# A change to a kernel

A Trainium2 kernel in raw Bass. Each change is traced through the code before it is run; then its result is given, and at the end why.

## The inputs

From the reference program:

~~~python
kernel_name = 'mk_adj_ffn_d2_adj_r2_0c82df'
~~~

The reference program's inputs, by name, type and shape:

~~~text
x: float32 [8, 1024, 128]
adj: int32 [8, 1024, 1024]
L0_gnn_W: float32 [256, 128]
L0_gnn_b: float32 [128]
L0_ffn_Wg: float32 [128, 8]
L0_ffn_bg: float32 [8]
L0_ffn_W1: float32 [8, 128, 512]
L0_ffn_b1: float32 [8, 512]
L0_ffn_W2: float32 [8, 512, 128]
L0_ffn_b2: float32 [8, 128]
L1_gnn_Wq: float32 [128, 128]
L1_gnn_Wk: float32 [128, 128]
L1_gnn_Wv: float32 [128, 128]
L1_gnn_Wo: float32 [128, 128]
L1_gnn_bo: float32 [128]
L1_ffn_router_w1: float32 [128, 64]
L1_ffn_router_b1: float32 [64]
L1_ffn_router_w2: float32 [64, 6]
L1_ffn_router_b2: float32 [6]
L1_ffn_expert_w1: float32 [6, 128, 128]
L1_ffn_expert_b1: float32 [6, 128]
L1_ffn_expert_w2: float32 [6, 128, 128]
L1_ffn_expert_b2: float32 [6, 128]
L1_ffn_expert_w3: float32 [6, 128, 128]
L1_ffn_expert_b3: float32 [6, 128]
~~~

## The kernel

This version passes the check below. Parts that the changes do not touch are left out, as marked.

~~~python
from contextlib import ExitStack
import concourse.bass as bass
from concourse import mybir
F32 = mybir.dt.float32
BF16 = mybir.dt.bfloat16
F16 = mybir.dt.float16
U8 = mybir.dt.uint8
I32 = mybir.dt.int32
U32 = mybir.dt.uint32
ALU = mybir.AluOpType
ACT = mybir.ActivationFunctionType
AX = mybir.AxisListType
GRAPHS, NODES, C = 8, 1024, 128
P = 128
TILES = NODES // P
HALF = 512
HTILES = HALF // P
SLOTS = 25
TOP = 32
ROUNDS = TOP // 8
ROWS = NODES + 1
E0, HID0 = 8, 512
HC = HID0 // P
E1, RH = 6, 64
EP = 8
HEADS, D = 8, 16
PARTS = 3
PAIRS = 6
QPART = [0, 1, 0, 1, 2, 0]
KPART = [0, 0, 1, 1, 0, 2]
SROWS = PAIRS * D
GH = 4
BIG = float(2 ** 30)
LOWEST = -3.0e38
EPS = 1e-5
ORDER0 = [(hf, e) for hf in range(2) for e in range(E0)]
FINDS_EARLY = 12
ORDER1 = [(hf, e) for hf in range(2) for e in range(E1)]
AHEAD = 2
UNITS_LATE = 4
def spread(main, extra):
    s, done = [], 0
    for n, step in enumerate(main):
        s.append(step)
        upto = (n + 1) * len(extra) // len(main)
        s += extra[done:upto]
        done = upto
    return s + extra[done:]
def schedule(att, unit, near, load):
# ... lines 50 to 52 left out
            scores.append(("mask", t))
            if t + 1 < TILES:
                scores.append(("load_mask", t + 1))
            scores += [("s", t, h) for h in range(HEADS)]
    finds = []
    if near:
        for t in range(AHEAD, TILES):
            finds += [("find", t, 0), ("find", t, 1)]
            if t + 2 < TILES:
                finds.insert(len(finds) - 1, ("load_adj", t + 2))
            finds.append(("pmax", t - AHEAD))
        finds += [("pmax", t) for t in range(TILES - AHEAD, TILES - 1)]
    def experts0(mine):
        s = []
        for k in range(len(mine) + 1):
            if k < len(mine):
                s += [("up0", mine[k], c) for c in range(HC)]
            if k > 0:
                s += [("down0", mine[k - 1], tt) for tt in range(HTILES)] + [("acc0", mine[k - 1])]
        return s
# ... lines 73 to 134 left out
    chain = []
# ... lines 136 to 146 left out
        chain += [("t0",)]
    if load:
        chain += [("next_adj", 0), ("next_adj", 1)]
    if unit:
        chain += [("v",), ("next_mask",)]
    if load:
        chain += [("load_x",), ("find", 0, 0)]
    if near:
        chain += [("cha", 0)]
    if load:
        chain += [("find", 0, 1)]
    if near:
        chain += [("chb", 0), ("chc", 0)]
    if load:
        chain += [("lnv", 0), ("ln", 0), ("store_x",), ("find", 1, 0), ("find", 1, 1)]
    experts1 = []
    if att:
        n1 = len(ORDER1)
        for k in range(n1 + 3):
            if k < n1:
                experts1.append(("u1", k))
# ... lines 168 to 179 left out
def signals(step):
    k = step[0]
    H = lambda *key: [("H", key, 1)]
    Y = lambda *key: [("Y", key, 1)]
# ... lines 184 to 200 left out
        return [(f"adj{step[1] % 2}", step, 16)]
    if k in ("load_mask", "next_mask"):
        return [("adjm", step, 16)]
    if k == "mask":
        return [("adjmf", step, 1)]
    if k == "find":
        return [("adjf", step, 1)] if step[2] == 0 else [("idx", step, 1)]
    if k == "pmax":
        return [(f"gat{step[1] % 2}", step, 16 * SLOTS), ("gf", step, 1), ("aggr", step, 1)]
    if k == "qT":
        return H("ta", 0) + H("ta", 1) + H("tq", 0) + H("tq", 1)
    if k == "qk":
        i = step[1]
        return (H("qk", i, 0) + H("qk", i, 1) + [("q1", ("q1", i, 0), 1), ("q1", ("q1", i, 1), 1),
                ("parts", step, 1), ("pd", step, 16), ("stack", step, 16 * PAIRS)])
# ... lines 216 to 252 left out
BANKS = {"A": 2, "H": 2, "Y": 2}
# ... lines 254 to 260 left out
        for step in self.steps:
# ... lines 262 to 274 left out
    def after(self, times):
        if times > 1:
            assert all((self.ring[n] - self.start["ring"].get(n, 0)) % BANKS[n] == 0 for n in self.ring)
        end = {n: self.start.get(n, 0) + times * c for n, c in self.count.items()}
        return {**self.start, **end, "ring": self.ring}
def graph_kernel(nc, x, adj, gW, gb, Wg, bg, W1, b1, W2, b2, Wq, Wk, Wv, Wo, bo,
                 rw1, rb1, rw2, rb2, ew1, eb1, ew2, eb2, ew3, eb3, out):
    ctx = ExitStack()
    with ctx:
        def sb(name, shape, dt=F32):
            return ctx.enter_context(nc.sbuf_tensor(name, shape, dt))
        def sem(name):
            return ctx.enter_context(nc.semaphore(name))
        table = nc.dram_tensor("table", (ROWS, C), F32, kind="Internal").ap()
        parts_dram = nc.dram_tensor("parts_dram", (2, PARTS, P, NODES), BF16, kind="Internal").ap()
# ... lines 290 to 302 left out
        EB1, EB2, RB1 = E0 * HC, E0 * HC + E1, E0 * HC + 2 * E1
        bias_diag = sb("bias_diag", [2 * TILES * EP, HTILES, C])
        ident = sb("ident", [P, P])
        identb = sb("identb", [P, P], BF16)
        countdown = sb("countdown", [P, NODES], F16)
        eidx = sb("eidx", [P, TILES, EP])
        pool_pad = sb("pool_pad", [1, 4])
        dve_pad = sb("dve_pad", [1, 4])
        xn0 = sb("xn0", [P, TILES, C])
        adj_sb = sb("adj_sb", [P, 2, NODES], I32)
        score = sb("score", [P, NODES], F16)
        top = sb("top", [P, 2, TOP])
        slot_idx = sb("slot_idx", [P, TILES, SLOTS], U32)
        floor = sb("floor", [P, TILES])
        keeps = [sb(f"keep{i}", [P, TILES]) for i in range(3)]
        G = sb("G", [P, 2, SLOTS, C])
        agg = sb("agg", [P, TILES, C])
        res_b = sb("res_b", [P, TILES, C])
        res_n = sb("res_n", [P, TILES, C])
        xn = sb("xn", [P, TILES, C])
        XT = sb("XT", [P, NODES])
        XT2 = sb("XT2", [P, NODES])
        XB = sb("XB", [P, NODES])
# ... lines 326 to 342 left out
        WT = sb("WT", [2 * TILES * EP, P])
# ... lines 344 to 346 left out
        HB = sb("HB", [P, 2, HC, HALF])
# ... lines 348 to 350 left out
        QS = sb("QS", [P, HEADS, NODES], BF16)
        KS = sb("KS", [P, HEADS, NODES], BF16)
        VS = sb("VS", [P, TILES, HEADS * (D + 1) + 32 - (D + 1)])
        VH = VS[:, :, 0:HEADS * (D + 1)].rearrange("p t (h e) -> p t h e", e=D + 1)
        parts = sb("parts", [P, PARTS, NODES], BF16)
        junk = parts[:, 0, :]
        MX = sb("MX", [P, HEADS, TILES])
# ... lines 358 to 363 left out
        XF = mask[:, 0:2, :].rearrange("p a n -> p (a n)").bitcast(F32)
        XQ = HB[:, 1, 0:2, :].rearrange("p a (t c) -> p (a t) c", c=C)
        rest = tmp
        CT = tmp
        ctxn = xn[:, 0:HTILES, :]
        ring_banks = {
            "A": [ctx.enter_context(nc.psum_tensor(f"PA{i}", [P, NODES], F32)) for i in range(2)],
            "H": [ctx.enter_context(nc.psum_tensor(f"PH{i}", [P, HALF], F32)) for i in range(2)],
            "Y": [ctx.enter_context(nc.psum_tensor(f"PY{i}", [P, HALF], F32)) for i in range(2)],
        }
        full = {f"{n}{i}": sem(f"psum_{n}{i}_full") for n, r in ring_banks.items() for i in range(len(r))}
        free = {f"{n}{i}": sem(f"psum_{n}{i}_free") for n, r in ring_banks.items() for i in range(len(r))}
        s_w = sem("weights_loaded")
        s_const = sem("constants_made")
        s_ident = sem("identity_zeroed")
        s_btp = sem("bias_transposed")
        s_bt = sem("bias_columns_copied")
        S = {name: sem(words) for name, words in {
            "var": "variance_ready", "sq": "deviation_ready", "xn0": "normed_input_ready",
            "xn": "normed_ready", "x1": "gnn_done", "xin": "x_loaded",
            "took": "residual_taken", "resx": "residual_loaded", "tab": "table_stored",
            "adj0": "adjacency_loaded0", "adj1": "adjacency_loaded1", "adjf": "adjacency_used",
            "adjm": "mask_adjacency_loaded", "adjmf": "mask_adjacency_used",
            "idx": "slot_indices_ready", "gat0": "neighbours_fetched0", "gat1": "neighbours_fetched1",
            "gf": "neighbours_used", "aggr": "aggregate_ready", "q1": "first_part_ready",
            "parts": "parts_ready", "pd": "parts_stored", "stack": "stacks_loaded",
            "dl": "router_input_ready", "ed": "router_exp_ready", "wts": "expert_weights_ready",
            "mp": "max_parts_ready", "ms": "max_rows_stacked", "out": "stored"}.items()}
        state = {n: 1 for n in free} | {"out": 16, "ring": {}}
        passes = []
        for g in range(-3, GRAPHS):
# ... lines 395 to 400 left out
        def over_passes(eng, body):
            for g, ps in passes:
                if g == 0:
                    with eng.Fori(0, GRAPHS - 3) as b:
                        body(ps, b, b)
                else:
                    body(ps, 0, g)
        def reached(ps, turn, name, key=None):
            here = ps.place[name, key] if key is not None else 0
            return turn * ps.count.get(name, 0) + (ps.start.get(name, 0) + here)
        def at(ps, turn, name, key=None):
            return S[name], reached(ps, turn, name, key)
        def psum(ps, key):
            return ring_banks[ps.bank[key][0]][int(ps.bank[key][1])]
        def ring_place(ps, turn, key):
            name = ps.bank[key]
            return name, turn * ps.count[name] + (ps.start[name] + ps.place["bank", key])
        def is_free(ps, turn, key):
            name, v = ring_place(ps, turn, key)
            return free[name], v - 1
        def is_taken(ps, turn, key):
            name, v = ring_place(ps, turn, key)
            return free[name], v
        def is_full(ps, turn, key):
            name, v = ring_place(ps, turn, key)
            return full[name], v - 1
        def filled(ps, key):
            return full[ps.bank[key]], 1
        def emptied(ps, key):
            return free[ps.bank[key]], 1
# ... lines 431 to 437 left out
        def held_by(eng, pad, pool=False):
            if pool:
                eng.tensor_tensor(pad[0:1, 0:1], pad[0:1, 1:2], pad[0:1, 2:3], ALU.add)
                eng.drain()
            else:
                eng.memset(pad[0:1, 0:1], 0.0)
# ... lines 444 to 463 left out
        N_LOADS = 16 * (len(loads) + len(late_loads))
        N_CONST = 6
        @block.sync
        def _(sp):
            sp.wait_ge(s_const, N_CONST)
            sp.dma_start(table[NODES:ROWS, :], zrows).then_inc(S["out"], 16)
            def body(ps, turn, b):
                for step in ps.steps:
                    kind = step[0]
                    if kind == "load_x":
                        if ps.near:
                            sp.wait_ge(*is_taken(ps, turn, ("xn", 1)))
                        sp.dma_start(xn0[:, :, :], x_v[b + 3, :, :, :]).then_inc(S["xin"], 16)
                    elif kind == "load_w":
                        for dst, src in loads + late_loads:
                            sp.dma_start(dst, src).then_inc(s_w, 16)
                    elif kind == "load_res":
                        if ps.unit:
                            sp.wait_ge(*at(ps, turn, "took", ("take",)))
                        sp.dma_start(res_n[:, :, :], x_v[b + 2, :, :, :]).then_inc(S["resx"], 16)
                    elif kind == "store_x":
                        sp.wait_ge(*at(ps, turn, "xn0", ("ln", 0)))
                        sp.dma_start(table[0:NODES, :].rearrange("(t p) c -> p t c", p=P),
                                     xn0[:, :, :]).then_inc(S["tab"], 16)
                    elif kind == "load_adj":
                        t = step[1]
                        sp.wait_ge(*at(ps, turn, "adjf", ("find", t - 2, 0) if t - 2 >= AHEAD else None))
                        sp.dma_start(adj_sb[:, t % 2, :], adj_v[b + 2, t, :, :]).then_inc(S[f"adj{t % 2}"], 16)
                    elif kind == "next_adj":
                        t = step[1]
                        if ps.near:
                            sp.wait_ge(*at(ps, turn, "adjf", ("find", TILES - 2 + t, 0)))
                        sp.dma_start(adj_sb[:, t, :], adj_v[b + 3, t, :, :]).then_inc(S[f"adj{t}"], 16)
                    elif kind == "load_mask":
                        t = step[1]
                        sp.wait_ge(*at(ps, turn, "adjmf", ("mask", t - 1)))
                        sp.dma_start(adjm[:, :], adj_v[b, t, :, :]).then_inc(S["adjm"], 16)
                    elif kind == "next_mask":
                        if ps.att:
                            sp.wait_ge(*at(ps, turn, "adjmf", ("mask", TILES - 1)))
                        sp.dma_start(adjm[:, :], adj_v[b + 1, 0, :, :]).then_inc(S["adjm"], 16)
                    elif kind == "qk":
                        i = step[1]
                        sp.wait_ge(*at(ps, turn, "parts", step))
                        sp.dma_start(parts_dram[i, :, :, :].rearrange("k p n -> p k n"),
                                     parts[:, :, :]).then_inc(S["pd"], 16)
                        sp.wait_ge(*at(ps, turn, "pd", step))
                        stack, which = ((QS, QPART), (KS, KPART))[i]
                        for j, k in enumerate(which):
                            sp.dma_start(stack[D * j:D * j + D, :, :],
                                         parts_v[i, k, :, :, :]).then_inc(S["stack"], 16)
                    elif kind == "mT":
                        sp.wait_ge(*is_taken(ps, turn, ("mT", 1)))
                        for k in range(PARTS):
                            sp.dma_start(QS[SROWS + k:SROWS + k + 1, :, :].rearrange("o h n -> o (h n)"),
                                         mT[0:HEADS * TILES, k, :]).then_inc(S["ms"], 16)
                    elif kind == "store":
                        sp.wait_ge(*is_taken(ps, turn, ("y1", len(ORDER1) - 1)))
                        sp.dma_start(out_v[b, :, :, :], res_f).then_inc(S["out"], 16)
            over_passes(sp, body)
            sp.wait_ge(S["out"], 16 * GRAPHS + 16)
        @block.gpsimd
        def _(pool):
            pool.memset(ident[:, :], 0.0).then_inc(s_ident, 1)
            pool.memset(identb[:, :], 0.0).then_inc(s_ident, 1)
            pool.memset(pool_pad[:, :], 0.0).then_inc(s_ident, 1)
            pool.memset(tmp[:, 0:2 * P], 0.0).then_inc(s_const, 1)
            pool.memset(bias_diag[:, :, :], 0.0).then_inc(s_const, 1)
            pool.iota(countdown[:, :], pattern=[[-1, NODES]], base=NODES, channel_multiplier=0,
                      allow_small_or_imprecise_dtypes=True).then_inc(s_const, 1)
            pool.iota(eidx[:, :, :], pattern=[[0, TILES], [1, EP]], base=0, channel_multiplier=0,
                      allow_small_or_imprecise_dtypes=True).then_inc(s_const, 1)
            pool.wait_ge(s_ident, 3)
            for m in (ident, identb):
                pool.affine_select(out=m[:, :], in_=m[:, :], compare_op=ALU.not_equal, fill=1.0,
                                   base=0, pattern=[[-1, P]], channel_multiplier=1).then_inc(s_const, 1)
            pool.wait_ge(s_const, N_CONST)
            pool.wait_ge(S["out"], 16)
            def body(ps, turn, b):
                if ps.near:
                    pool.wait_ge(*at(ps, turn, "tab"))
                    for t in range(TILES):
                        pool.wait_ge(*at(ps, turn, "idx", ("find", t, 1) if t >= AHEAD else None))
                        held_by(pool, pool_pad, True)
                        if t >= 2:
                            pool.wait_ge(*at(ps, turn, "gf", ("pmax", t - 2)))
                            held_by(pool, pool_pad, True)
                        for s in range(SLOTS):
                            pool.indirect_dma_start(
                                G[:, t % 2, s, :], None, table,
                                bass.IndirectOffsetOnAxis(slot_idx[:, t, s:s + 1], axis=0),
                                bounds_check=ROWS - 1, oob_is_err=False).then_inc(S[f"gat{t % 2}"], 16)
            over_passes(pool, body)
        @block.vector
        def _(dve):
            def settle(ins):
                dve.drain()
                return ins
            def moments(ps, turn, i):
                if i == 0:
                    dve.wait_ge(*at(ps, turn, "xin", ("load_x",)))
                src = (xn0, res_n, res_b, res_b)[i]
                for t in range(TILES):
                    dve.bn_stats(st[:, t, :], src[:, t, :])
                dve.drain()
                for t in range(TILES):
                    dve.bn_aggr(mv[:, t, :], st[:, t, :])
                dve.drain()
                settle(dve.tensor_scalar(sd[:, :], mv[:, :, 1], EPS, None, ALU.add).then_inc(S["var"], 1))
            def norm(ps, turn, step):
                i = step[1]
# ... lines 575 to 586 left out
                if i == 2:
                    dve.drain()
                    for t in range(TILES):
                        ins = dve.tensor_scalar(XQ[:, t, :], xn[:, t, :], keeps[1][:, t:t + 1], None, ALU.mult)
                ins.then_inc(S["xn0" if i == 0 else "xn"], 1)
                dve.drain()
            def find(ps, turn, t, part):
                tp = top[:, t % 2, :]
                if part == 0:
                    dve.wait_ge(*at(ps, turn, f"adj{t % 2}", ("load_adj" if t >= AHEAD else "next_adj", t)))
                    settle(dve.scalar_tensor_tensor(out=score[:, :], in0=adj_sb[:, t % 2, :], scalar=0,
                                                    in1=countdown[:, :], op0=ALU.not_equal,
                                                    op1=ALU.mult).then_inc(S["adjf"], 1))
                for r in (range(0, 2) if part == 0 else range(2, ROUNDS)):
                    settle(dve.max(tp[:, 8 * r:8 * r + 8], score[:, :]))
                    if r < ROUNDS - 1:
                        settle(dve.match_replace(score[:, :], tp[:, 8 * r:8 * r + 8], score[:, :], 0.0))
                if part == 1:
                    dve.tensor_scalar(slot_idx[:, t, :], tp[:, 0:SLOTS], -1.0, float(NODES),
                                      ALU.mult, ALU.add).then_inc(S["idx"], 1)
                    dve.tensor_scalar(keeps[2][:, t:t + 1], tp[:, 0:1], 0.0, None, ALU.is_gt)
                    settle(dve.tensor_scalar(floor[:, t:t + 1], tp[:, SLOTS:SLOTS + 1], 0.0, LOWEST,
                                             ALU.is_gt, ALU.mult))
            def pool_max(ps, turn, t):
                dve.wait_ge(*at(ps, turn, f"gat{t % 2}", ("pmax", t)))
                settle(dve.tensor_reduce(out=agg[:, t, :], in_=G[:, t % 2, :, :].rearrange("p s c -> p c s"),
                                         axis=AX.X, op=ALU.max).then_inc(S["gf"], 1))
                settle(dve.tensor_scalar(agg[:, t, :], agg[:, t, :], floor[:, t:t + 1], None,
                                         ALU.max).then_inc(S["aggr"], 1))
            def gnn_add(ps, turn):
                dve.wait_ge(*at(ps, turn, "resx", ("load_res",)))
                held_by(dve, dve_pad)
                for hf in range(2):
                    key = ("gnn", hf)
                    dve.wait_ge(*is_full(ps, turn, key))
                    y = psum(ps, key)[:, :].rearrange("p (t c) -> p t c", c=C)
                    tm = tmp[:, :].rearrange("p (t c) -> p t c", c=C)
                    ins = dve.tensor_tensor(tm, y, gb_b[:, :].unsqueeze(1).to_broadcast([P, HTILES, C]), ALU.add)
                    ins.then_inc(*emptied(ps, key))
                    dve.drain()
                    ins = dve.scalar_tensor_tensor(out=res_n[:, htiles[hf], :], in0=tm, scalar=0.0,
                                                   in1=res_n[:, htiles[hf], :], op0=ALU.max, op1=ALU.add)
                    if hf == 1:
                        ins.then_inc(S["x1"], 1)
                    dve.drain()
            def two_best(ps, turn, step):
                layer = step[1]
                if layer == 0:
                    dve.wait_ge(*is_full(ps, turn, ("lg0",)))
                    ins = dve.tensor_tensor(lg[:, :, 0:E0],
                                            psum(ps, ("lg0",))[:, 0:TILES * E0].rearrange("p (t e) -> p t e", e=E0),
                                            bg_b[:, :].unsqueeze(1).to_broadcast([P, TILES, E0]), ALU.add)
                    ins.then_inc(*emptied(ps, ("lg0",)))
                    dve.drain()
                    values = lg
                else:
                    dve.wait_ge(*is_full(ps, turn, ("lg1",)))
                    ins = dve.tensor_tensor(lg[:, :, 0:E1],
                                            psum(ps, ("lg1",))[:, 0:TILES * E1].rearrange("p (t e) -> p t e", e=E1),
# ... lines 646 to 670 left out
            def weigh(ps, turn, step):
                layer = step[1]
                dve.wait_ge(*at(ps, turn, "ed", ("cha", layer)))
                settle(dve.tensor_scalar(w1st[:, :], ed[:, :], 1.0, None, ALU.add))
                settle(dve.reciprocal(w1st[:, :], w1st[:, :]))
                settle(dve.tensor_tensor(w2nd[:, :], ed[:, :], w1st[:, :], ALU.mult))
                for i, w in enumerate((w1st, w2nd)):
                    dve.tensor_tensor(pick[:, i, :, :], pick[:, i, :, :],
                                      w[:, :].unsqueeze(2).to_broadcast([P, TILES, EP]), ALU.mult)
                dve.drain()
                settle(dve.tensor_tensor(wts[layer][:, layer * TILES:(layer + 1) * TILES, :], pick[:, 0, :, :], pick[:, 1, :, :],
                                         ALU.add).then_inc(S["wts"], 1))
# ... lines 683 to 697 left out
            def combine(ps, turn, layer, i):
                hf, e = (ORDER0, ORDER1)[layer][i]
                res = (res_n, res_f)[layer]
                key = (f"y{layer}", i)
                dve.wait_ge(*is_full(ps, turn, key))
                for tt in range(HTILES):
                    t = hf * HTILES + tt
                    ins = dve.scalar_tensor_tensor(out=res[:, t, :], in0=psum(ps, key)[:, tt * C:(tt + 1) * C],
                                                   scalar=wts[layer][:, layer * TILES + t, e:e + 1], in1=res[:, t, :],
                                                   op0=ALU.mult, op1=ALU.add)
                ins.then_inc(*emptied(ps, key))
                dve.drain()
            def split_parts(ps, turn, i):
                for hf in range(2):
                    cols = half[hf]
                    key = ("qk", i, hf)
                    dve.wait_ge(*at(ps, turn, "q1", ("q1", i, hf)))
                    ins = dve.tensor_tensor(rest[:, :], psum(ps, key)[:, :], parts[:, 0, cols], ALU.subtract)
                    ins.then_inc(*emptied(ps, key))
                    dve.drain()
                    settle(dve.tensor_copy(parts[:, 1, cols], rest[:, :]))
# ... lines 719 to 723 left out
            for bank in free.values():
                dve.memset(dve_pad[:, 0:1], 0.0).then_inc(bank, 1)
                dve.drain()
            dve.memset(VS[:, :, :], 0.0)
            dve.memset(KS[SROWS:SROWS + PARTS, :, :], 1.0)
            dve.memset(mparts[:, :, :], 0.0)
            dve.memset(lg[:, :, :], -1.0)
            dve.memset(pr_sb[:, :, :], -1.0)
            for w in wts:
                dve.memset(w[:, :, :], 0.0)
            for k in keeps:
                dve.memset(k[:, :], 0.0)
            dve.drain()
            dve.memset(VH[:, :, :, D:D + 1], 1.0)
            dve.drain()
            def body(ps, turn, b):
                for step in ps.steps:
                    kind = step[0]
                    if kind == "lnv":
                        moments(ps, turn, step[1])
                    elif kind == "ln":
                        norm(ps, turn, step)
                    elif kind == "bias":
                        dve.wait_ge(s_btp, 1)
                        settle(dve.tensor_copy(bias_T[:, :], ring_banks["Y"][0][:, 0:P]).then_inc(s_bt, 1))
                    elif kind == "find":
                        find(ps, turn, step[1], step[2])
                    elif kind == "pmax":
                        pool_max(ps, turn, step[1])
                    elif kind == "gnn_add":
                        gnn_add(ps, turn)
                    elif kind == "cha":
                        two_best(ps, turn, step)
# ... lines 757 to 813 left out
                    elif kind == "fin":
                        _, qh, g = step
                        key = ("av", qh, g)
                        dve.wait_ge(*is_full(ps, turn, key))
                        dve.tensor_copy(CT[:, :], psum(ps, key)[:, :]).then_inc(*emptied(ps, key))
                        dve.drain()
                        key = ("ctx", qh, g)
                        dve.wait_ge(*is_full(ps, turn, key))
                        c4 = psum(ps, key)[:, :].rearrange("p (q h d) -> p q h d", h=GH, d=32)
                        settle(dve.reciprocal(rden[:, :, :], c4[:, :, :, D]))
                        cn = ctxn[:, :, g * GH * D:(g + 1) * GH * D].rearrange("p q (h d) -> p q h d", d=D)
                        ins = dve.tensor_tensor(cn, c4[:, :, :, 0:D],
                                                rden[:, :, :].unsqueeze(3).to_broadcast([P, HTILES, GH, D]), ALU.mult)
                        ins.then_inc(*emptied(ps, key))
                        dve.drain()
                    elif kind == "proj":
                        qh = step[1]
                        key = ("proj", qh)
                        dve.wait_ge(*is_full(ps, turn, key))
                        y = psum(ps, key)[:, :].rearrange("p (t c) -> p t c", c=C)
                        ins = dve.tensor_tensor(res_b[:, htiles[qh], :], res_b[:, htiles[qh], :], y, ALU.add)
                        ins.then_inc(*emptied(ps, key))
                        dve.drain()
                        settle(dve.tensor_tensor(res_b[:, htiles[qh], :], res_b[:, htiles[qh], :],
                                                 bo_b[:, :].unsqueeze(1).to_broadcast([P, HTILES, C]), ALU.add))
            over_passes(dve, body)
        @block.scalar
        def _(act):
            def copy_out(dst, ps, turn, key):
                act.wait_ge(*is_full(ps, turn, key))
                act.activation(dst, psum(ps, key)[:, :], ACT.Copy).then_inc(*emptied(ps, key))
            def body(ps, turn, b):
                for step in ps.steps:
                    kind = step[0]
                    if kind == "lnv":
                        act.wait_ge(*at(ps, turn, "var", ("ln", step[1])))
                        act.activation(sq[:, :], sd[:, :], ACT.Sqrt).then_inc(S["sq"], 1)
                    elif kind == "gnn":
                        for hf in range(2):
                            copy_out(XT[:, half[hf]], ps, turn, ("xn", hf))
                            copy_out(XT2[:, half[hf]], ps, turn, ("agg", hf))
# ... lines 855 to 859 left out
                    elif kind == "qk":
                        i = step[1]
                        for hf in range(2):
                            key = ("qk", i, hf)
                            act.wait_ge(*is_full(ps, turn, key))
                            if i == 1 and hf == 0:
                                act.wait_ge(*at(ps, turn, "pd", ("qk", 0)))
                            act.activation(parts[:, 0, half[hf]], psum(ps, key)[:, :],
                                           ACT.Copy).then_inc(S["q1"], 1)
                    elif kind == "v":
                        for hf in range(2):
                            key = ("v", hf)
                            act.wait_ge(*is_full(ps, turn, key))
                            act.activation(VH[:, htiles[hf], :, 0:D],
                                                   psum(ps, key)[:, :].rearrange("p (t h d) -> p t h d", h=HEADS, d=D),
                                                   ACT.Copy).then_inc(*emptied(ps, key))
                    elif kind == "t0":
                        for hf in range(2):
# ... lines 878 to 900 left out
                    elif kind == "t1":
                        for hf in range(2):
                            copy_out(XF[:, half[hf]], ps, turn, ("t1", hf))
                        for hf in range(2):
                            key = ("r1", hf)
                            act.wait_ge(*is_full(ps, turn, key))
                            act.activation(XT2[0:RH, half[hf]], psum(ps, key)[0:RH, :], ACT.Relu,
                                                   bias=bias_T[0:RH, RB1:RB1 + 1]).then_inc(*emptied(ps, key))
                    elif kind in ("u1", "u2"):
                        j = step[1]
                        hf, e = ORDER1[j]
                        act.wait_ge(*is_full(ps, turn, step))
                        k, col = (0, EB1) if kind == "u1" else (2, EB2)
                        act.activation(HB[:, 0, k + j % 2, :], psum(ps, step)[:, :], ACT.Relu,
                                               bias=bias_T[:, col + e:col + e + 1]).then_inc(*emptied(ps, step))
            over_passes(act, body)
        @block.tensor
        def _(pe):
            def transposes(ps, turn, key, src, hf):
                pe.wait_ge(*is_free(ps, turn, key))
                for tt in range(HTILES):
                    ins = pe.transpose(psum(ps, key)[:, tt * P:(tt + 1) * P], src[:, hf * HTILES + tt, :], ident[:, :])
                ins.then_inc(*filled(ps, key))
            def rows_times(ps, turn, key, srcT, hf, weight):
                pe.wait_ge(*is_free(ps, turn, key))
                for tt in range(HTILES):
                    t = hf * HTILES + tt
                    ins = pe.matmul(psum(ps, key)[:, tt * C:(tt + 1) * C], srcT[:, t * P:(t + 1) * P], weight,
                                    start=True, stop=True)
                ins.then_inc(*filled(ps, key))
            def body(ps, turn, b):
                for step in ps.steps:
                    kind = step[0]
                    if kind == "bias":
                        pe.wait_ge(s_w, N_LOADS)
                        pe.wait_ge(s_const, N_CONST)
                        pe.transpose(ring_banks["Y"][0][:, 0:P], bias_rows, ident[:, :]).then_inc(s_btp, 1)
                        pe.wait_ge(s_bt, 1)
                    elif kind == "gnn":
                        pe.wait_ge(*at(ps, turn, "xn0"))
                        pe.wait_ge(*at(ps, turn, "aggr", ("pmax", TILES - 1)))
                        for hf in range(2):
                            transposes(ps, turn, ("xn", hf), xn0, hf)
                            transposes(ps, turn, ("agg", hf), agg, hf)
                            pe.wait_ge(*is_taken(ps, turn, ("xn", hf)))
                            pe.wait_ge(*is_taken(ps, turn, ("agg", hf)))
                            key = ("gnn", hf)
                            pe.wait_ge(*is_free(ps, turn, key))
                            for tt in range(HTILES):
                                t = hf * HTILES + tt
                                o = psum(ps, key)[:, tt * C:(tt + 1) * C]
                                pe.matmul(o, XT[:, t * P:(t + 1) * P], gW_sb[:, 0, :], start=True, stop=False)
                                ins = pe.matmul(o, XT2[:, t * P:(t + 1) * P], gW_sb[:, 1, :], start=False, stop=True)
                            ins.then_inc(*filled(ps, key))
                    elif kind == "qT":
                        pe.wait_ge(*at(ps, turn, "xn", ("ln", 2)))
                        for hf in range(2):
                            transposes(ps, turn, ("ta", hf), xn, hf)
# ... lines 959 to 1125 left out
_INS = ['x', 'adj', 'L0_gnn_W', 'L0_gnn_b', 'L0_ffn_Wg', 'L0_ffn_bg', 'L0_ffn_W1', 'L0_ffn_b1', 'L0_ffn_W2',
# ... lines 1127 to 1129 left out
def kernel(**inputs):
# ... lines 1131 to 1135 left out
    for name in _INS:
        a = np.ascontiguousarray(inputs[name])
        arrays[f"in_{name}"] = a
        args.append(nc.dram_tensor(f"in_{name}", a.shape, mybir.dt.from_np(a.dtype), kind="ExternalInput").ap())
    out = nc.dram_tensor("out_x", (GRAPHS, NODES, C), F32, kind="ExternalOutput").ap()
# ... lines 1141 to 1144 left out
~~~

## The check

Each version is built for the chip and then run in the instruction-level simulator with its race detector on. The run must end, and the outputs must be finite and agree with the reference within bounds. A version can fail by a data race, a semaphore race, a deadlock, NaN or inf, wrong values, a read of memory that it has not written, or a refusal by the build. The simulator fills memory that was never written with NaN and refuses most reads of bytes that still belong to an earlier tile.

## Change 1, to the kernel above

~~~diff
--- before.py
+++ after.py
@@ -34,8 +34,9 @@
 LOWEST = -3.0e38
 EPS = 1e-5
 ORDER0 = [(hf, e) for hf in range(2) for e in range(E0)]
-FINDS_EARLY = 12
+FINDS_EARLY = 14
 ORDER1 = [(hf, e) for hf in range(2) for e in range(E1)]
+CLASS_SLOTS = (8, 16)
 AHEAD = 2
 UNITS_LATE = 4
 def spread(main, extra):
@@ -56,11 +57,14 @@
             scores += [("s", t, h) for h in range(HEADS)]
     finds = []
     if near:
+        finds.append(("deg", AHEAD))
         for t in range(AHEAD, TILES):
-            finds += [("find", t, 0), ("find", t, 1)]
+            finds.append(("find", t))
             if t + 2 < TILES:
-                finds.insert(len(finds) - 1, ("load_adj", t + 2))
+                finds.append(("load_adj", t + 2))
             finds.append(("pmax", t - AHEAD))
+            if t + 1 < TILES:
+                finds.append(("deg", t + 1))
         finds += [("pmax", t) for t in range(TILES - AHEAD, TILES - 1)]
     def experts0(mine):
         s = []
@@ -150,15 +154,15 @@
     if unit:
         chain += [("v",), ("next_mask",)]
     if load:
-        chain += [("load_x",), ("find", 0, 0)]
+        chain += [("load_x",), ("deg", 0)]
     if near:
         chain += [("cha", 0)]
     if load:
-        chain += [("find", 0, 1)]
+        chain += [("find", 0)]
     if near:
         chain += [("chb", 0), ("chc", 0)]
     if load:
-        chain += [("lnv", 0), ("ln", 0), ("store_x",), ("find", 1, 0), ("find", 1, 1)]
+        chain += [("lnv", 0), ("ln", 0), ("store_x",), ("deg", 1), ("find", 1)]
     experts1 = []
     if att:
         n1 = len(ORDER1)
@@ -204,9 +208,11 @@
     if k == "mask":
         return [("adjmf", step, 1)]
     if k == "find":
-        return [("adjf", step, 1)] if step[2] == 0 else [("idx", step, 1)]
+        return [("adjf", step, 1), ("idx", step, 1)]
+    if k == "deg":
+        return H(*step) + [("dg", step, 1), ("cat", step, 1)]
     if k == "pmax":
-        return [(f"gat{step[1] % 2}", step, 16 * SLOTS), ("gf", step, 1), ("aggr", step, 1)]
+        return [(f"gat{step[1] % 2}", step, 16 * SLOTS), ("aggr", step, 1)]
     if k == "qT":
         return H("ta", 0) + H("ta", 1) + H("tq", 0) + H("tq", 1)
     if k == "qk":
@@ -306,11 +312,19 @@
         identb = sb("identb", [P, P], BF16)
         countdown = sb("countdown", [P, NODES], F16)
         eidx = sb("eidx", [P, TILES, EP])
+        ones = sb("ones", [P, 1])
+        less = sb("less", [P, 2])
         pool_pad = sb("pool_pad", [1, 4])
         dve_pad = sb("dve_pad", [1, 4])
         xn0 = sb("xn0", [P, TILES, C])
         adj_sb = sb("adj_sb", [P, 2, NODES], I32)
         score = sb("score", [P, NODES], F16)
+        edges = sb("edges", [P, NODES], U8)
+        degree = sb("degree", [P, 1])
+        excess = sb("excess", [P, 2])
+        above = sb("above", [1, 2])
+        above_sum = sb("above_sum", [1, 1])
+        degree_class = sb("degree_class", [1, TILES], I32)
         top = sb("top", [P, 2, TOP])
         slot_idx = sb("slot_idx", [P, TILES, SLOTS], U32)
         floor = sb("floor", [P, TILES])
@@ -385,7 +399,7 @@
             "adj0": "adjacency_loaded0", "adj1": "adjacency_loaded1", "adjf": "adjacency_used",
             "adjm": "mask_adjacency_loaded", "adjmf": "mask_adjacency_used",
             "idx": "slot_indices_ready", "gat0": "neighbours_fetched0", "gat1": "neighbours_fetched1",
-            "gf": "neighbours_used", "aggr": "aggregate_ready", "q1": "first_part_ready",
+            "dg": "degree_excess_ready", "cat": "degree_class_ready", "aggr": "aggregate_ready", "q1": "first_part_ready",
             "parts": "parts_ready", "pd": "parts_stored", "stack": "stacks_loaded",
             "dl": "router_input_ready", "ed": "router_exp_ready", "wts": "expert_weights_ready",
             "mp": "max_parts_ready", "ms": "max_rows_stacked", "out": "stored"}.items()}
@@ -487,12 +501,12 @@
                                      xn0[:, :, :]).then_inc(S["tab"], 16)
                     elif kind == "load_adj":
                         t = step[1]
-                        sp.wait_ge(*at(ps, turn, "adjf", ("find", t - 2, 0) if t - 2 >= AHEAD else None))
+                        sp.wait_ge(*at(ps, turn, "adjf", ("find", t - 2) if t - 2 >= AHEAD else None))
                         sp.dma_start(adj_sb[:, t % 2, :], adj_v[b + 2, t, :, :]).then_inc(S[f"adj{t % 2}"], 16)
                     elif kind == "next_adj":
                         t = step[1]
                         if ps.near:
-                            sp.wait_ge(*at(ps, turn, "adjf", ("find", TILES - 2 + t, 0)))
+                            sp.wait_ge(*at(ps, turn, "adjf", ("find", TILES - 2 + t)))
                         sp.dma_start(adj_sb[:, t, :], adj_v[b + 3, t, :, :]).then_inc(S[f"adj{t}"], 16)
                     elif kind == "load_mask":
                         t = step[1]
@@ -543,16 +557,31 @@
                 if ps.near:
                     pool.wait_ge(*at(ps, turn, "tab"))
                     for t in range(TILES):
-                        pool.wait_ge(*at(ps, turn, "idx", ("find", t, 1) if t >= AHEAD else None))
+                        pool.wait_ge(*at(ps, turn, "idx", ("find", t) if t >= AHEAD else None))
                         held_by(pool, pool_pad, True)
                         if t >= 2:
-                            pool.wait_ge(*at(ps, turn, "gf", ("pmax", t - 2)))
+                            pool.wait_ge(*at(ps, turn, "aggr", ("pmax", t - 2)))
                             held_by(pool, pool_pad, True)
-                        for s in range(SLOTS):
+                        def fetch(s, times=1):
                             pool.indirect_dma_start(
                                 G[:, t % 2, s, :], None, table,
                                 bass.IndirectOffsetOnAxis(slot_idx[:, t, s:s + 1], axis=0),
-                                bounds_check=ROWS - 1, oob_is_err=False).then_inc(S[f"gat{t % 2}"], 16)
+                                bounds_check=ROWS - 1, oob_is_err=False).then_inc(S[f"gat{t % 2}"], 16 * times)
+                        few, some = CLASS_SLOTS
+                        which = pool.value_load(degree_class[0:1, t:t + 1], min_val=0, max_val=2)
+                        for s in range(few - 2):
+                            fetch(s)
+                        with pool.If(which < 1):
+                            fetch(few - 2, (SLOTS - few + 2) // 2)
+                            fetch(few - 1, (SLOTS - few + 3) // 2)
+                        with pool.If(which > 0):
+                            for s in range(few - 2, some - 1):
+                                fetch(s)
+                            with pool.If(which < 2):
+                                fetch(some - 1, SLOTS - some + 1)
+                            with pool.If(which > 1):
+                                for s in range(some - 1, SLOTS):
+                                    fetch(s)
             over_passes(pool, body)
         @block.vector
         def _(dve):
@@ -590,27 +619,45 @@
                         ins = dve.tensor_scalar(XQ[:, t, :], xn[:, t, :], keeps[1][:, t:t + 1], None, ALU.mult)
                 ins.then_inc(S["xn0" if i == 0 else "xn"], 1)
                 dve.drain()
-            def find(ps, turn, t, part):
+            def find(ps, turn, t):
                 tp = top[:, t % 2, :]
-                if part == 0:
-                    dve.wait_ge(*at(ps, turn, f"adj{t % 2}", ("load_adj" if t >= AHEAD else "next_adj", t)))
-                    settle(dve.scalar_tensor_tensor(out=score[:, :], in0=adj_sb[:, t % 2, :], scalar=0,
-                                                    in1=countdown[:, :], op0=ALU.not_equal,
-                                                    op1=ALU.mult).then_inc(S["adjf"], 1))
-                for r in (range(0, 2) if part == 0 else range(2, ROUNDS)):
-                    settle(dve.max(tp[:, 8 * r:8 * r + 8], score[:, :]))
-                    if r < ROUNDS - 1:
-                        settle(dve.match_replace(score[:, :], tp[:, 8 * r:8 * r + 8], score[:, :], 0.0))
-                if part == 1:
-                    dve.tensor_scalar(slot_idx[:, t, :], tp[:, 0:SLOTS], -1.0, float(NODES),
-                                      ALU.mult, ALU.add).then_inc(S["idx"], 1)
-                    dve.tensor_scalar(keeps[2][:, t:t + 1], tp[:, 0:1], 0.0, None, ALU.is_gt)
-                    settle(dve.tensor_scalar(floor[:, t:t + 1], tp[:, SLOTS:SLOTS + 1], 0.0, LOWEST,
-                                             ALU.is_gt, ALU.mult))
+                few, some = CLASS_SLOTS
+                dve.wait_ge(*at(ps, turn, "cat", ("deg", t)))
+                held_by(dve, dve_pad[:, 2:3])
+                which = dve.value_load(degree_class[0:1, t:t + 1], min_val=0, max_val=2)
+                dve.wait_ge(*at(ps, turn, f"adj{t % 2}", ("load_adj" if t >= AHEAD else "next_adj", t)))
+                dve.scalar_tensor_tensor(out=score[:, :], in0=adj_sb[:, t % 2, :], scalar=0,
+                                         in1=countdown[:, :], op0=ALU.not_equal,
+                                         op1=ALU.mult).then_inc(S["adjf"], 1)
+                settle(dve.memset(tp[:, few:TOP], 0.0))
+                settle(dve.max(tp[:, 0:few], score[:, :]))
+                with dve.If(which > 0):
+                    settle(dve.match_replace(score[:, :], tp[:, 0:few], score[:, :], 0.0))
+                    settle(dve.max(tp[:, few:some], score[:, :]))
+                    with dve.If(which > 1):
+                        for r in range(some // 8, ROUNDS):
+                            settle(dve.match_replace(score[:, :], tp[:, 8 * r - 8:8 * r], score[:, :], 0.0))
+                            settle(dve.max(tp[:, 8 * r:8 * r + 8], score[:, :]))
+                dve.tensor_scalar(slot_idx[:, t, :], tp[:, 0:SLOTS], -1.0, float(NODES),
+                                  ALU.mult, ALU.add).then_inc(S["idx"], 1)
+                dve.tensor_scalar(keeps[2][:, t:t + 1], tp[:, 0:1], 0.0, None, ALU.is_gt)
+                settle(dve.tensor_scalar(floor[:, t:t + 1], tp[:, SLOTS:SLOTS + 1], 0.0, LOWEST,
+                                         ALU.is_gt, ALU.mult))
             def pool_max(ps, turn, t):
+                few, some = CLASS_SLOTS
                 dve.wait_ge(*at(ps, turn, f"gat{t % 2}", ("pmax", t)))
-                settle(dve.tensor_reduce(out=agg[:, t, :], in_=G[:, t % 2, :, :].rearrange("p s c -> p c s"),
-                                         axis=AX.X, op=ALU.max).then_inc(S["gf"], 1))
+                held_by(dve, dve_pad[:, 2:3])
+                which = dve.value_load(degree_class[0:1, t:t + 1], min_val=0, max_val=2)
+                def most(slots):
+                    settle(dve.tensor_reduce(out=agg[:, t, :], in_=G[:, t % 2, 0:slots, :].rearrange("p s c -> p c s"),
+                                             axis=AX.X, op=ALU.max))
+                with dve.If(which < 1):
+                    most(few)
+                with dve.If(which > 0):
+                    with dve.If(which < 2):
+                        most(some)
+                    with dve.If(which > 1):
+                        most(SLOTS)
                 settle(dve.tensor_scalar(agg[:, t, :], agg[:, t, :], floor[:, t:t + 1], None,
                                          ALU.max).then_inc(S["aggr"], 1))
             def gnn_add(ps, turn):
@@ -728,6 +775,9 @@
             dve.memset(KS[SROWS:SROWS + PARTS, :, :], 1.0)
             dve.memset(mparts[:, :, :], 0.0)
             dve.memset(lg[:, :, :], -1.0)
+            dve.memset(ones[:, :], 1.0)
+            for i in range(2):
+                dve.memset(less[:, i:i + 1], -float(CLASS_SLOTS[i]))
             dve.memset(pr_sb[:, :, :], -1.0)
             for w in wts:
                 dve.memset(w[:, :, :], 0.0)
@@ -747,7 +797,7 @@
                         dve.wait_ge(s_btp, 1)
                         settle(dve.tensor_copy(bias_T[:, :], ring_banks["Y"][0][:, 0:P]).then_inc(s_bt, 1))
                     elif kind == "find":
-                        find(ps, turn, step[1], step[2])
+                        find(ps, turn, step[1])
                     elif kind == "pmax":
                         pool_max(ps, turn, step[1])
                     elif kind == "gnn_add":
@@ -845,7 +895,21 @@
             def body(ps, turn, b):
                 for step in ps.steps:
                     kind = step[0]
-                    if kind == "lnv":
+                    if kind == "deg":
+                        t = step[1]
+                        act.wait_ge(*at(ps, turn, f"adj{t % 2}", ("load_adj" if t >= AHEAD else "next_adj", t)))
+                        act.activation(edges[:, :], adj_sb[:, t % 2, :], ACT.Abs, accum_out=degree[:, :])
+                        act.drain()
+                        for i in range(2):
+                            ins = act.activation(excess[:, i:i + 1], degree[:, :], ACT.Relu, bias=less[:, i:i + 1])
+                        ins.then_inc(S["dg"], 1)
+                        act.wait_ge(*is_full(ps, turn, step))
+                        act.activation(above[:, :], psum(ps, step)[0:1, 0:2], ACT.Sign,
+                                       accum_out=above_sum[:, :]).then_inc(*emptied(ps, step))
+                        act.drain()
+                        act.activation(degree_class[0:1, t:t + 1], above_sum[:, :], ACT.Copy).then_inc(S["cat"], 1)
+                        act.drain()
+                    elif kind == "lnv":
                         act.wait_ge(*at(ps, turn, "var", ("ln", step[1])))
                         act.activation(sq[:, :], sd[:, :], ACT.Sqrt).then_inc(S["sq"], 1)
                     elif kind == "gnn":
@@ -931,7 +995,12 @@
             def body(ps, turn, b):
                 for step in ps.steps:
                     kind = step[0]
-                    if kind == "bias":
+                    if kind == "deg":
+                        pe.wait_ge(*at(ps, turn, "dg", step))
+                        pe.wait_ge(*is_free(ps, turn, step))
+                        pe.matmul(psum(ps, step)[0:1, 0:2], ones[:, :], excess[:, :],
+                                  start=True, stop=True).then_inc(*filled(ps, step))
+                    elif kind == "bias":
                         pe.wait_ge(s_w, N_LOADS)
                         pe.wait_ge(s_const, N_CONST)
                         pe.transpose(ring_banks["Y"][0][:, 0:P], bias_rows, ident[:, :]).then_inc(s_btp, 1)
~~~

### Trace

1. The diff in order.
 - `FINDS_EARLY` becomes 14, and `CLASS_SLOTS = (8, 16)` is new.
 - Schedule: `("find", t, part)` becomes `("deg", t)` followed by `("find", t)`. `deg` 0 and 1 sit in the chain, 2 to 7 in `finds`.
 - `signals`: `find` gives adjf and idx; `deg` gives one H bank plus dg and cat; `pmax` drops gf.
 - New SBUF: `ones`, `less`, `edges`, `degree`, `excess`, `above`, `above_sum`, `degree_class`. New semaphores: dg, cat.
 - SP: the adjf keys are renamed.
 - Pool: wait on aggr in place of gf, `value_load`, conditional fetches with larger increments.
 - DVE: `find` and `pool_max` branch on the class, and the prologue gains memsets of `ones` and `less`.
 - ACT: `deg` branch (Abs, two Relu, Sign, Copy). PE: a 1x2 matmul per `deg`.

2. Do the gather counts still reach 16*25 = 400 per tile?
 - Every class fetches s = 0..5, which is 6 units of 16.
 - Class 0: s=6 with (25-8+2)//2 = 9, and s=7 with (25-8+3)//2 = 10. 6+9+10 = 25.
 - Class 1: s = 6..14 is 9 units, and s=15 carries 25-16+1 = 10. 6+9+10 = 25.
 - Class 2: s = 6..14 and 15..24 give 19, so 25 again.
 `pmax` waits for the whole 400, which needs every increment, so no partial count can meet it. Larger multiples of 16 are allowed on this path: the Trainium skill's DMA page says Pool adds the excess.

3. Does a smaller class lose neighbours? Class 0 needs every row to have at most 8 edges, because each Relu(degree-8) summed over partitions must be 0. Sign of the two sums gives 0, 1 or 2. `tp[:, few:TOP]` is zeroed, so unused slot indices are 1024, the zero row. `floor` reads `tp[:, 25:26]`, which is 0 for a short row. That makes the final max use 0*LOWEST, and the reduce covers 8 or 16 slots. For a full group of exactly 8 the floor is 0, as it was when the padding row was fetched. The values agree, provided adj is 0/1; how it is drawn is not printed.

4. Is G safe without gf? Pool waits for aggr of `pmax` t-2. That increment sits on the floor op after a drained `tensor_reduce`, so it comes later than gf did. For t < 2 there was no wait before and there is none now; the idx wait at the pass boundary is unchanged in form. Nothing is lost here.

5. Is `adj_sb` overwritten while ACT still reads it? ACT's Abs reads `adj_sb[:, t % 2, :]`. SP waits for adjf from `find` t-2, whose DVE code first waits for cat of `deg` t-2. cat follows the Abs and a drain on ACT. The reload is ordered after the ACT read.

6. `degree_class`: is entry 0 rewritten before its readers finish? The next `deg` 0 needs `next_adj` 0, which waits for adjf of `find` 6. On DVE, `find` 6 follows `pmax` 3, so `pmax` 0 has already loaded entry 0. `pmax` 0 itself waited for Pool's gathers, which follow Pool's own load. Entry 1 goes the same way through `find` 7. Pool's first read is reached through idx, after DVE's cat wait.

7. Scratch on ACT: `degree` is drained before the Relus. `excess` goes to PE through dg and comes back through the full wait before the next Relu. `above` and `above_sum` are drained before Copy. PSUM: output `[0:1, 0:2]` of one H bank, FP32, start and stop both True, read after full. Eight extra H users per pass keep parity with 2 banks.

8. New constants: who writes `less` before its first read, and what orders the two engines? Writer, in the DVE prologue: `dve.memset(less[:, i:i + 1], -float(CLASS_SLOTS[i]))`, after memsets of `VS`, `KS`, `mparts` and `lg`. No `then_inc` is on it. Reader: `act.activation(excess[:, i:i + 1], degree[:, :], ACT.Relu, bias=less[:, i:i + 1])`.
 Pass g=-3, by the printed chain: with only load true, `next_adj` 0 and 1, `load_x`, `deg` 0, `find` 0, `lnv`. ACT's only printed wait before that Relu is adj0 reaching 16. adj0 comes from SP. SP waited for `s_const` at 6, and all six increments are Pool's: tmp, bias_diag, two iotas, two affine_selects. `next_adj` skips its adjf wait because `ps.near` is false. So the whole chain Pool -> SP -> DMA -> ACT contains no DVE event.

9. Could another ACT step in that pass supply one? `lnv` waits for var from DVE but comes after `deg` 0. The printed ACT block has no code before `over_passes`, and its `gnn`, `qk`, `v` steps belong to later passes. `schedule` and ACT's body are partly left out; no printed line supplies such a wait.

10. The same question for `ones` on PE. PE waits for dg (from ACT) and for the bank free count. The free increments come from `dve.memset(dve_pad[:, 0:1], 0.0).then_inc(bank, 1)`, issued and drained before the `ones` memset, so they do not cover it. If `bias` precedes `deg` 0, `pe.wait_ge(s_bt, 1)` would cover `ones`; that place is not printed. It would do nothing for `less` on ACT.

11. Timing of the `less` pair. `KS[SROWS:SROWS + PARTS, :, :]` is 8*1024 elements; at one per cycle at 0.96 GHz it takes about 8.5 us, and `VS` another 1.3 us. The adjacency load may well land sooner, so ACT could even read `less` unwritten, giving NaN in `excess`. Whichever comes first in time, the read and the write stay unordered.

12. Weighing. Fetch counts, class arithmetic, adjacency reuse and `degree_class` reuse hold. The unordered DVE write and ACT read of `less` exists on every schedule, with `ones` on PE as a possible second. An uninitialised read or NaN is the timing-dependent face of the same fault. The expected report is a data race on `less`.

Verdict before the run: it fails with a data race (chance of passing: 17 in 100).

### Result

The version read memory that it had not written, or went out of bounds.

~~~text
RuntimeError: Attempt to read data for sbuf tensor less (id: 25) accessed memory that's uninitialized
~~~

## Trying a fix

Step 8 found it: `less` (id 25) is the [P, 2] bias of the Relu pair, read in `deg` 0 before DVE's memset. Pool, whose `s_const` chain already reaches ACT, should write it; `ones` (step 10) moves too, reaching PE through dg.

~~~diff
--- before.py
+++ after.py
@@ -477,5 +477,5 @@
             late_loads.append((bias_diag[(TILES + t) * EP:(TILES + t) * EP + E1, t % HTILES, :], eb3))
         N_LOADS = 16 * (len(loads) + len(late_loads))
-        N_CONST = 6
+        N_CONST = 9
         @block.sync
         def _(sp):
@@ -544,4 +544,7 @@
             pool.memset(tmp[:, 0:2 * P], 0.0).then_inc(s_const, 1)
             pool.memset(bias_diag[:, :, :], 0.0).then_inc(s_const, 1)
+            pool.memset(ones[:, :], 1.0).then_inc(s_const, 1)
+            for i in range(2):
+                pool.memset(less[:, i:i + 1], -float(CLASS_SLOTS[i])).then_inc(s_const, 1)
             pool.iota(countdown[:, :], pattern=[[-1, NODES]], base=NODES, channel_multiplier=0,
                       allow_small_or_imprecise_dtypes=True).then_inc(s_const, 1)
@@ -776,7 +779,4 @@
             dve.memset(mparts[:, :, :], 0.0)
             dve.memset(lg[:, :, :], -1.0)
-            dve.memset(ones[:, :], 1.0)
-            for i in range(2):
-                dve.memset(less[:, i:i + 1], -float(CLASS_SLOTS[i]))
             dve.memset(pr_sb[:, :, :], -1.0)
             for w in wts:
@@ -978,4 +978,5 @@
                         act.activation(HB[:, 0, k + j % 2, :], psum(ps, step)[:, :], ACT.Relu,
                                                bias=bias_T[:, col + e:col + e + 1]).then_inc(*emptied(ps, step))
+            act.wait_ge(s_const, N_CONST)
             over_passes(act, body)
         @block.tensor
~~~

Pool now makes nine `s_const` increments, all counted by N_CONST, and ACT waits for them before its first pass, so `less` is written before the Relu. PE reads `ones` only after dg, which ACT raises later still. Pool waits for nothing before these memsets, so no cycle arises. The remaining risk is a fault that the early stop hid, such as a race around the register loads and branches or a deadlock in the schedule. Chance of passing: 72 in 100.

The patched version passed the check.

The run confirms that `less` is written in time once Pool makes it; the patched version was not run on a chip. The move cures the fault and keeps the whole change. `act.wait_ge(s_const, N_CONST)` likely adds nothing, because ACT's adjacency load is issued only after SP's wait on `s_const`. No run tested that wait or the move of `ones` alone, so neither is proven necessary.

## Why change 1 failed

The deciding rule is in the Trainium skill's architecture overview: engines run in parallel and are ordered only by semaphores. Before the change neither `less` nor `ones` existed, and the printed ACT biases came from `bias_T`.

A chip has the same hazard. Stale bytes as bias can give a too low class and drop neighbours, although some stale values, such as zero, only raise the class.

The trace in hindsight. Steps 8 and 9 found the right pair and the missing wait; the error lies in how step 12 ranked the symptoms. Step 11 wrote that ACT "could even read `less` unwritten", and step 12 then demoted this to "the timing-dependent face of the same fault" and forecast a race report, without checking which report would come first.

Step 11's own figures pointed the other way. The `KS` memset covers 8*1024 elements, about 8.5 us, and `VS` covers 1208, about 1.3 us, both ahead of `less`. One adjacency tile is 128*1024*4 = 524288 bytes, about 3.2 us by the skill's DMA fit, after Pool's constants. SP's full step order is not printed, and the time of Pool's constants and of the Abs before the Relu is not counted, so this is a rough estimate, but it favours ACT reading first, which the simulator refuses as unwritten.

Step 11's mention of NaN in `excess` is also off: the read was refused before any value arose. Step 10's suspicion of `ones` on PE was rightly left open, since the place of `bias` is not printed; the patched version orders that pair in any case. Steps 2 and 4 hold on recount.

To carry over. When a change makes another engine read a constant set in an engine's prologue, look for a chain of semaphore waits from that memset to the first read. If there is none, the change is wrong whichever comes first; to forecast the report, compare the work queued ahead of the memset with the reader's path, since a reader that arrives first meets unwritten memory.
